# A change to a kernel

A Trainium2 kernel in raw Bass. Each change is traced through the code before it is run; then its result is given, and at the end why.

## The inputs

From the reference program:

~~~python
kernel_name = 'mk_hybrid_d2_jaxref_r8_2f08df'
~~~

The reference program's inputs, by name, type and shape:

~~~text
L0_attn_a_hidden_states: float32 [1, 1024, 256]
L0_attn_a_Wq: float32 [256, 256]
L0_attn_a_bq: float32 [256]
L0_attn_a_Wk: float32 [256, 256]
L0_attn_a_bk: float32 [256]
L0_attn_a_Wv: float32 [256, 256]
L0_attn_a_bv: float32 [256]
L0_attn_a_Wo: float32 [256, 256]
L0_attn_a_bo: float32 [256]
L0_attn_a_truth_gate: float32 [1]
L0_attn_a_balance_gate: float32 [1]
L0_attn_a_order_gate: float32 [1]
L0_attn_a_justice_gate: float32 [1]
L0_attn_a_harmony_gate: float32 [1]
L0_attn_b_Wq: float32 [256, 192]
L0_attn_b_Wk: float32 [256, 192]
L0_attn_b_Wv: float32 [256, 384]
L0_attn_b_Wa: float32 [256, 6]
L0_attn_b_Wb: float32 [256, 6]
L0_attn_b_Wg: float32 [256, 384]
L0_attn_b_Wo: float32 [384, 256]
L0_attn_b_conv_wq: float32 [192, 4]
L0_attn_b_conv_wk: float32 [192, 4]
L0_attn_b_conv_wv: float32 [384, 4]
L0_attn_b_A_log: float32 [6]
L0_attn_b_dt_bias: float32 [6]
L0_attn_b_norm_weight: float32 [64]
L0_ffn_W_up: float32 [1024, 256]
L0_ffn_W_gate: float32 [1024, 256]
L0_ffn_W_down: float32 [256, 1024]
L1_attn_a_key: float32 [2, 256, 256]
L1_attn_a_value: float32 [2, 256, 256]
L1_attn_a_Wqkv: float32 [768, 256]
L1_attn_a_Wproj: float32 [256, 256]
L1_attn_a_bproj: float32 [256]
L1_attn_b_Wqd: float32 [256, 64]
L1_attn_b_Wqu: float32 [64, 256]
L1_attn_b_Wqr: float32 [64, 1024]
L1_attn_b_Wkvd: float32 [256, 64]
L1_attn_b_Wku: float32 [64, 256]
L1_attn_b_Wvu: float32 [64, 256]
L1_attn_b_Wkr: float32 [256, 64]
L1_attn_b_Wo: float32 [256, 256]
L1_ffn_gate_w: float32 [8, 256]
L1_ffn_w_up: float32 [704, 256]
L1_ffn_w_gate: float32 [704, 256]
L1_ffn_w_down: float32 [256, 704]
L1_ffn_up_A: float32 [8, 16, 256]
L1_ffn_up_B: float32 [8, 704, 16]
L1_ffn_gate_A: float32 [8, 16, 256]
L1_ffn_gate_B: float32 [8, 704, 16]
L1_ffn_down_A: float32 [8, 16, 704]
L1_ffn_down_B: float32 [8, 256, 16]
~~~

## The kernel

This version passes the check below. Parts that the changes do not touch are left out, as marked.

~~~python
from contextlib import ExitStack
import numpy as np
import concourse.bass as bass
from concourse import mybir
F32 = mybir.dt.float32
BF16 = mybir.dt.bfloat16
U32 = mybir.dt.uint32
ALU = mybir.AluOpType
ACT = mybir.ActivationFunctionType
AX = mybir.AxisListType
P = 128
S = 1024
# ... lines 13 to 37 left out
        self.psum = self.ps("psum", [P, 8, HALF], F32)
# ... lines 39 to 55 left out
class Norm:
    PAIRS, BEHIND = NT // 2, 3
    def __init__(self, core, tag, scope, room=None):
        self.core, sem = core, lambda n: core.sem(f"{tag}_next_{n}")
# ... lines 60 to 65 left out
        core = self.core
# ... lines 67 to 76 left out
        core, two = self.core, slice(2 * p, 2 * p + 2)
# ... lines 78 to 85 left out
    def act(self, act):
        core = self.core
        def take(p):
            act.wait_ge(self.turned, p + 1)
            act.activation(core.XNT[:, :, 2 * p * P:(2 * p + 2) * P],
                           core.psum[:, p, :].rearrange("p (f n) -> p f n", f=KT), ACT.Copy).then_inc(self.taken, 1)
# ... lines 92 to 159 left out
        self.core, self.sources = core, sources
# ... lines 161 to 165 left out
        core, n = self.core, KT * DE // SLICES
# ... lines 167 to 171 left out
        self.half = core.sb("half_scales", [P, 2], F32, scope)
# ... lines 173 to 220 left out
def ternary_ffn(nc, core, tag, weights, loads):
    scale, ups, gates, downs = weights.scale, weights.ups, weights.gates, weights.downs
    X, XNT, psum = core.X, core.XNT, core.psum
# ... lines 224 to 227 left out
    with ExitStack() as tmp:
# ... lines 229 to 237 left out
        with nc.Block() as block:
# ... lines 239 to 267 left out
            def _(act):
                for half in range(NH2):
                    for k in range(KT):
                        act.activation(XP[:, 0, k, cols(half)], XNT[:, k, cols(half)], ACT.Copy).then_inc(x_high, 1)
                    for k in range(KT):
                        act.wait_ge(x_rest, half * KT + k + 1)
                        act.activation(XP[:, 1, k, cols(half)], xr[:, k, cols(half)], ACT.Copy).then_inc(x_mid, 1)
                for u in range(len(units) + 2):
# ... lines 276 to 281 left out
                    if 1 <= u <= len(units):
                        e, half = units[u - 1]
                        act.wait_ge(hid, u)
                        act.activation(HP[:, 0, e, cols(half)], h32[:, (u - 1) % 2, :], ACT.Copy).then_inc(h_high, 1)
                    if u >= 2:
                        e, half = units[u - 2]
                        act.wait_ge(h_rest, u - 1)
                        act.activation(HP[:, 1, e, cols(half)], hr[:, u % 2, :], ACT.Copy).then_inc(h_mid, 1)
# ... lines 290 to 332 left out
def attention_heads(nc, core, tag, causal, V, O, q_max, k_max, keys, queries, shift_row, exp_kw,
                    shift_dt, mask=None, head_loads=None, prep=None, rope=None, aside=None):
    psum, ident = core.psum, core.ident
# ... lines 336 to 363 left out
    with ExitStack() as tmp:
# ... lines 365 to 380 left out
        with nc.Block() as block:
# ... lines 382 to 566 left out
            def _(act):
                def keep_out(h):
# ... lines 569 to 571 left out
                    act.activation(oT[:, h % 2, :], psum[:, PVB, 0:D], ACT.Copy).then_inc(o_kept, 1)
# ... lines 573 to 611 left out
def attention16(nc, core, tag, early, wv_d, wo_d, biases, gates, pos_d, next_loads, aside=None):
    X, XNT, psum, ident = core.X, core.XNT, core.psum, core.ident
    sem = lambda n: core.sem(f"{tag}_{n}")
    wq, wk, first_loaded, _ = early
    with ExitStack() as tmp:
# ... lines 617 to 619 left out
        with ExitStack() as tmp2:
# ... lines 621 to 636 left out
            hi, r1, mid, lo = (sem(n) for n in ("high", "rest", "middle", "low"))
# ... lines 638 to 653 left out
            class Prep:
# ... lines 655 to 689 left out
                def act(act):
                    def keep_full(n, half):
                        which, f = ORDER[n] // 2, ORDER[n] % 2
                        act.wait_ge(qk_ready, NH2 * n + half + 1)
                        if n >= 2:
                            act.wait_ge(r1, n - 1)
                            act.wait_ge(hi, n - 1)
# ... lines 697 to 701 left out
                    def high(n):
                        act.wait_ge(full_done, NH2 * (n + 1))
                        act.activation(parts[:, ORDER[n], 0, :], full[:, n % 2, :], ACT.Copy).then_inc(hi, 1)
                    def middle(n):
                        act.wait_ge(r1, n + 1)
                        act.activation(parts[:, ORDER[n], 1, :], rest[:, n % 2, :], ACT.Copy).then_inc(mid, 1)
                    def keep_v(t):
                        act.wait_ge(v_ready, 2 * (t // 2) + 2)
                        act.activation(V[:, t, :, 0:HD], psum[:, 4 + t // 2, (t % 2) * D:(t % 2 + 1) * D].rearrange(
                            "p (h d) -> p h d", d=HD), ACT.Copy,
# ... lines 712 to 733 left out
                def split(eng, n):
                    eng.wait_ge(hi, n + 1)
                    if n >= 2:
                        eng.wait_ge(lo, n - 1)
# ... lines 738 to 741 left out
                def split_low(eng, n):
                    eng.wait_ge(mid, n + 1)
                    eng.tensor_tensor(parts[:, ORDER[n], 2, :], rest[:, n % 2, :], parts[:, ORDER[n], 1, :],
                                      ALU.subtract).then_inc(lo, 1)
# ... lines 746 to 775 left out
            class Stacks:
                @staticmethod
                def stack(sp, h):
# ... lines 779 to 787 left out
                    sp.wait_ge(hi, n + 1)
                    copies(QS, f, 0, ROWS_012, 3)
                    sp.wait_ge(hi, n + 2)
# ... lines 791 to 795 left out
                    sp.wait_ge(lo, n + 1)
                    copies(QS, f, 2, ROWS_0, 1)
                    sp.wait_ge(lo, n + 2)
# ... lines 799 to 821 left out
def project_out(nc, core, tag, O, wo, next_loads, tiles=KT, OT=None, xn=None):
    X, psum, ident = core.X, core.psum, core.ident
    turned, kept, ready, added = (core.sem(f"{tag}_{n}") for n in ("o_turned", "o_features", "proj", "added"))
    with ExitStack() as tmp:
        OT = core.sb("attended_features", [P, tiles, S], F32, tmp) if OT is None else OT
        norm = Norm(core, tag, tmp, xn)
        with nc.Block() as block:
# ... lines 829 to 852 left out
            def _(act):
                for n in range(NH2 * tiles):
                    half, f = n // tiles, n % tiles
                    act.wait_ge(turned, n + 1)
                    act.activation(OT[:, f, half * HALF:(half + 1) * HALF], psum[:, n % 4, :],
                                   ACT.Copy).then_inc(kept, 1)
# ... lines 859 to 866 left out
GH, GK, GV = 6, 32, 64
# ... lines 868 to 871 left out
T32, T16 = 32, 16
# ... lines 873 to 877 left out
NBT = 3
CB = GH * (S // P) // NBT
# ... lines 880 to 895 left out
def gated_delta(nc, core, tag, d, early):
    def keep_busy(pe, bank_of, n):
        for _ in range(n):
            pe.matmul(psum[:, bank_of, :], ident[:], XNT[:, 0, 0:HALF], start=True, stop=True)
    X, XNT, psum, ident = core.X, core.XNT, core.psum, core.ident
    sem = lambda n: core.sem(f"{tag}_{n}")
    with ExitStack() as tmp:
# ... lines 903 to 915 left out
        with ExitStack() as mid_scope:
# ... lines 917 to 922 left out
            outer = sbm("outer_products", [P, 2 * (T16 // 2) ** 2])
# ... lines 924 to 931 left out
            def compact_diagonals(act, pair):
                n, s = slot_of(2 * NT * pair)
                for q in range(4):
                    act.activation(AD[n][group(q), s:s + 2 * NT, :], EA[group(q), 2 * NT * pair:2 * NT * (pair + 1), group(q)],
                                   ACT.Copy).then_inc(compact[n], 1)
# ... lines 937 to 945 left out
            def diagonal(a):
                return a[:].rearrange("p (d r) -> p d r", d=2)[:, :, 0:T16 * T32].rearrange("p d (t j) -> p d t j", j=T32)
            def substitute(dve, n, steps):
                step = swept[n]
                a, t = diagonal(flat["minus_a_blocks"][n]), diagonal(flat["t_blocks"][n])
                if 0 in steps:
                    dve.wait_ge(t_eye, 16 * NG)
                    dve.wait_ge(laid[n], 1)
                for i in steps:
                    rows, cols = T16 - 1 - i, i + 1
                    prod = outer[:, 0:2 * rows * cols].rearrange("p (d t j) -> p d t j", d=2, j=cols)
                    if i:
                        dve.wait_ge(step, 2 * i)
                    dve.tensor_tensor(prod, a[:, :, i, i + 1:T16].unsqueeze(3).broadcast_to([P, 2, rows, cols]),
                                      t[:, :, i, 0:cols].unsqueeze(2).broadcast_to([P, 2, rows, cols]),
                                      ALU.mult).then_inc(step, 1)
                    dve.wait_ge(step, 2 * i + 1)
                    dve.tensor_tensor(t[:, :, i + 1:, 0:cols], t[:, :, i + 1:, 0:cols], prod,
                                      ALU.add).then_inc(step, 1)
                if T16 - 2 in steps:
                    dve.wait_ge(step, 2 * (T16 - 1))
# ... lines 967 to 977 left out
            with ExitStack() as tmp2:
# ... lines 979 to 982 left out
                with ExitStack() as tmp3:
# ... lines 984 to 998 left out
                    with nc.Block() as block:
# ... lines 1000 to 1053 left out
                        def _(act):
# ... lines 1055 to 1058 left out
                            for f in range(NF + 1):
# ... lines 1060 to 1062 left out
                                if f < NF:
                                    act.wait_ge(proj, f + 1)
                                    act.activation(Y[:, f, :], psum[:, 2 * (f % 2):2 * (f % 2) + 2, :
                                                                    ].rearrange("p a n -> p (a n)"),
                                                   ACT.Copy, scale=cw[:, f, TAPS - 1:TAPS]).then_inc(tapped, 1)
                                for t in GATES[f]:
                                    gate(t)
                                if f >= 1:
                                    for half in range(NH2):
                                        n = 2 * (f - 1) + half
                                        act.wait_ge(turned, n + 1)
                                        act.activation(YT[:, 4 * half:4 * half + 4, (f - 1) * P:f * P],
                                                       psum[:, 4 + n % 2, :].rearrange("p (t n) -> p t n", t=4),
                                                       ACT.Copy).then_inc(kept, 1)
                        @block.vector
                        def _(dve):
# ... lines 1079 to 1082 left out
                            dve.tensor_reduce(high_half[:], ident[:].rearrange("p (q a) -> p q a", a=T32)[:, :, T16:],
# ... lines 1084 to 1097 left out
                with ExitStack() as tmp3:
# ... lines 1099 to 1108 left out
                    with nc.Block() as block:
# ... lines 1110 to 1123 left out
                        def _(pe):
# ... lines 1125 to 1132 left out
                            keep_busy(pe, 7, 6)
                        @block.scalar
                        def _(act):
# ... lines 1136 to 1147 left out
                            act.activation(GT[:], psum[0:NT * GH, 2, 0:P], ACT.Copy).then_inc(gt_kept, 1)
# ... lines 1149 to 1199 left out
            with ExitStack() as tmp2:
# ... lines 1201 to 1215 left out
                with nc.Block() as block:
# ... lines 1217 to 1230 left out
                    def _(pe):
# ... lines 1232 to 1243 left out
                        def p_and_a(n):
# ... lines 1245 to 1250 left out
                            if n in (0, 2, 4):
                                keep_busy(pe, 2 + 2 * (n % 3), 1)
# ... lines 1253 to 1260 left out
                        for n in range(EACH):
                            if n == 2:
                                keep_busy(pe, 2, 1)
# ... lines 1264 to 1267 left out
                    def _(act):
                        def keep(n):
# ... lines 1270 to 1272 left out
                            act.activation(o[0:w, f, half * HALF:(half + 1) * HALF], psum[0:w, n % 2, :],
                                           ACT.Copy).then_inc(kept[0], 1)
# ... lines 1275 to 1320 left out
            TT = core.sb("t_inverse_transposed", [P, GH * NT, P], F32, mid_scope)
            nWT = core.sb("minus_w_features", [P, 2, S], F32, mid_scope)
            with ExitStack() as tmp2:
                sb2 = lambda n, shape, dt=F32: core.sb(n, shape, dt, tmp2)
                T64 = sb2("t_first_half", [P, GH * NT, P // 2])
                X32 = sb2("a_times_t", [P, NBT, CB, T32])
# ... lines 1327 to 1329 left out
                rows_placed, joined, y64_kept = ([sem(f"{n}_{b}") for b in range(NBT)] for n in
                                                 ("t_rows_placed", "other_blocks_joined", "y64_kept"))
                x_in, x_kept, y_in, w_in, w_kept = (sem(n) for n in ("x_in", "x_kept", "y_in", "w_in", "w_kept"))
                x64_in, x64_kept, y64_in = (sem(n) for n in ("x64_in", "x64_kept", "y64_in"))
                joined_first = sem("first_blocks_joined")
                W_OF = ((range(0, 4), P), (range(4, GH), QKW - P))
                chunks = lambda b: range(b * CB, (b + 1) * CB)
                blk = lambda b: slice(b * CB, (b + 1) * CB)
                bank = lambda b, i: psum[:, 2 * (b % BANKS) + i, 0:CB * T32].rearrange("p (c n) -> p c n", n=T32)
                last_half = lambda a, half: a[:, 2 * CB:].rearrange("p (h t) n -> p h t n", t=NT)[:, :, 4 * half:4 * half + 4]
                last_bank = lambda half: psum[:, 4 + half, :].rearrange("p (h t n) -> p h t n", t=4, n=P // 2)
                half_bank = lambda b: psum[:, 2 * (b % BANKS):2 * (b % BANKS) + 2, :].rearrange("p a (c n) -> p (a c) n", n=P // 2)[:, 0:CB]
                lo, hi = slice(0, P // 2), slice(P // 2, P)
                BANKS = 3
                def t_rows(q, c):
                    n, s = slot_of(c)
                    return AD[n][group(q), s, :]
                def t_columns(q, c):
                    n, s = slot_of(c)
                    return MA[n][group(q), s, :]
                X16 = lambda b: X32[:, b].rearrange("p c n -> p (c n)")
                sixteen = lambda a: a.rearrange("p (c n) -> p c n", n=T16)
                def keep_x16(act, b):
                    act.wait_ge(x16_in, b + 1)
                    act.activation(X16(b)[:, 0:CB * T16], psum[:, 2 * b, 0:CB * T16], ACT.Copy).then_inc(x16_kept, 1)
                def add_y16(dve, b):
                    n, s = slot_of(b * CB)
                    dve.wait_ge(y16_in, b + 1)
                    o = AD[n][:, s:s + CB, 0:T16]
                    dve.scalar_tensor_tensor(o, sixteen(psum[:, 2 * b + 1, 0:CB * T16]), high_half[:, 0:1], o,
                                             ALU.mult, ALU.add).then_inc(t32_done, 1)
                def place_rows(copy, b, **kw):
                    n, s = slot_of(b * CB)
                    for q in (0, 1):
                        copy(T64[group(q), blk(b), group(q)], AD[n][group(q), s:s + CB, :], **kw).then_inc(rows_placed[b], 1)
                def place_columns(copy, b, **kw):
                    n, s = slot_of(b * CB)
                    for q in range(4):
                        copy(TT[group(q), blk(b), group(q)], MA[n][group(q), s:s + CB, :], **kw).then_inc(columns_placed, 1)
                def join_first(copy, b, **kw):
                    copy(T64[group(1), blk(b), group(0)], bank(b, 0)[group(1)], **kw).then_inc(joined_first, 1)
                def join(copy, b, **kw):
                    for q in (0, 2):
                        copy(TT[group(q), blk(b), group(q + 1)], bank(b, 1)[group(q)], **kw).then_inc(joined[b], 1)
                with nc.Block() as block:
                    @block.tensor
                    def _(pe):
                        def w_features(f, half):
                            for b in (range(2), (2,))[f]:
                                pe.wait_ge(y64_kept[b], half + 1 if f else 1)
                                pe.wait_ge(joined[b], 2)
                                pe.wait_ge(columns_placed, 4 * b + 4)
                            if f:
                                pe.wait_ge(w_kept, half + 1)
                            for j in range(4):
                                t = 4 * half + j
                                for h in W_OF[f][0]:
                                    last = pe.matmul(psum[32 * (h % 4):32 * (h % 4) + 32, 6 + half, j * P:(j + 1) * P],
                                                     KBE[:, t, h, :], TT[:, h * NT + t, :], start=True, stop=True)
                            last.then_inc(w_in, 1)
                        def x16(b):
                            pe.wait_ge(t_turned[slot_of(b * CB)[0]], 1)
                            for i, c in enumerate(chunks(b)):
                                for q in range(4):
                                    last = pe.matmul(psum[group(q), 2 * b, i * T16:(i + 1) * T16], EA[group(q), c, group(q)],
                                                     t_rows(q, c)[:, 0:T16], start=True, stop=True)
                            last.then_inc(x16_in, 1)
                        def y16(b):
                            pe.wait_ge(t_turned[slot_of(b * CB)[0]], 2)
                            pe.wait_ge(x16_kept, b + 1)
                            for i, c in enumerate(chunks(b)):
                                for q in range(4):
                                    last = pe.matmul(psum[group(q), 2 * b + 1, i * T16:(i + 1) * T16], t_columns(q, c),
                                                     X16(b)[group(q), i * T16:(i + 1) * T16], start=True, stop=True)
                            last.then_inc(y16_in, 1)
                        def x32(b):
                            pe.wait_ge(t32_done, b + 1)
                            for i, c in enumerate(chunks(b)):
                                for q in (0, 2):
                                    last = pe.matmul(bank(b, 0)[group(q + 1), i], EA[group(q), c, group(q + 1)],
                                                     t_rows(q, c), start=True, stop=True)
                            last.then_inc(x_in, 1)
                        def y32(b):
                            pe.wait_ge(x_kept, 2 * (b + 1))
                            pe.wait_ge(t_turned[slot_of(b * CB)[0]], 3)
                            for i, c in enumerate(chunks(b)):
                                pe.matmul(bank(b, 0)[group(1), i], t_columns(1, c), X32[group(1), b, i],
                                          start=True, stop=True)
                            for i, c in enumerate(chunks(b)):
                                for q in (1, 3):
                                    last = pe.matmul(bank(b, 1)[group(q - 1), i], X32[group(q), b, i],
                                                     t_columns(q, c), start=True, stop=True)
                            last.then_inc(y_in, 1)
                        def x64_waits(b):
# ... lines 1424 to 1430 stand in the diff
                            if i == CB - 1:
                                last.then_inc(x64_in, 1)
                        def x64_last(half, i):
                            c = 2 * CB + NT * (i // 4) + 4 * half + i % 4
                            last = pe.matmul(last_bank(half)[hi, i // 4, i % 4], EA[lo, c, hi], T64[lo, c],
                                             start=True, stop=True)
                            if i == CB // 2 - 1:
# ... lines 1438 to 1443 stand in the diff
                            last = pe.matmul(half_bank(b)[lo, i], T64[hi, c], TT[hi, c, hi], start=True, stop=True)
                            if i == CB - 1:
                                last.then_inc(y64_in, 1)
                        def y64_last(half, i):
                            c = 2 * CB + NT * (i // 4) + 4 * half + i % 4
                            last = pe.matmul(last_bank(half)[lo, i // 4, i % 4], T64[hi, c], TT[hi, c, hi],
                                             start=True, stop=True)
                            if i == CB // 2 - 1:
                                last.then_inc(y64_in, 1)
                        pe.wait_ge(swept[0], T16)
                        keep_busy(pe, 6, kept_busy)
# ... lines 1455 to 1466 stand in the diff
                            x64(1, i)
                            y64(0, i)
                        x32(2)
                        y64_waits(1)
                        for i in range(CB):
                            y64(1, i)
                        y32(2)
# ... lines 1474 to 1488 stand in the diff
                    @block.scalar
                    def _(act):
                        def keep_w(f, half):
                            w = W_OF[f][1]
                            act.wait_ge(w_in, NH2 * f + half + 1)
                            act.activation(nWT[0:w, f, half * HALF:(half + 1) * HALF], psum[0:w, 6 + half, :],
                                           ACT.Copy, scale=-1.0).then_inc(w_kept, 1)
                        def keep_x32(b):
                            act.wait_ge(x_in, b + 1)
                            for q in (1, 3):
                                act.activation(X32[group(q), b], bank(b, 0)[group(q)], ACT.Copy).then_inc(x_kept, 1)
                        def keep_x64(b):
                            act.wait_ge(x64_in, b + 1)
                            act.activation(T64[hi, blk(b)], half_bank(b)[hi], ACT.Copy).then_inc(x64_kept, 1)
                        copy = dict(func=ACT.Copy)
                        compact_diagonals(act, 2)
                        for o in (T64[group(0), :, group(1)], TT[group(1), :, group(0)], TT[group(3), :, group(2)],
                                  TT[hi, :, lo]):
                            rows, _, n = o.shape
                            act.activation(o, core.ones_sq[P - rows:, 0:n].unsqueeze(1).broadcast_to([rows, GH * NT, n]),
                                           ACT.Copy, scale=0.0).then_inc(zeroed, 1)
                        for b in range(2):
                            keep_x16(act, b)
                        for b in range(2):
                            act.wait_ge(t32_done, b + 1)
                            place_rows(act.activation, b, **copy)
                            keep_x32(b)
                        for b in range(2):
                            act.wait_ge(y_in, b + 1)
                            join_first(act.activation, b, **copy)
# ... lines 1519 to 1529 stand in the diff
                        keep_w(0, 0)
                        keep_w(0, 1)
                        for half in range(2):
                            act.wait_ge(x64_in, 3 + half)
                            act.activation(last_half(T64, half)[hi], last_bank(half)[hi], ACT.Copy).then_inc(x64_kept, 1)
                        for half in range(NH2):
                            keep_w(1, half)
                    @block.vector
                    def _(dve):
                        lay_a_blocks(dve, 0)
                        substitute(dve, 0, range(T16 - 1))
# ... lines 1541 to 1553 stand in the diff
                            place_columns(dve.tensor_copy, b)
                        add_y16(dve, 2)
                        dve.wait_ge(t32_done, 3)
# ... lines 1557 to 1564 stand in the diff
                            dve.wait_ge(y64_in, 3 + half)
                            dve.tensor_copy(last_half(TT[:, :, hi], half)[lo], last_bank(half)[lo]).then_inc(y64_kept[2], 1)
            O = core.sb("delta_out", [P, NT, VWD], F32, mid_scope)
            wo = core.sb("delta_wo", [P, 3, D], F32, mid_scope)
            with ExitStack() as tmp2:
                sb2 = lambda n, shape, dt=F32: core.sb(n, shape, dt, tmp2)
                St = sb2("state", [P, 2, GV])
                SD = EA.rearrange("p c n -> p (c n)")[:, 0:16 * GV].rearrange("p (a f h n) -> p a f h n", a=2, f=2, h=4)
                own = sb2("own_block", [P, 4, GV])
                U = sb2("u", [P, 2, VWD])
                spare = EA.rearrange("p c n -> p (c n)")[:, 16 * GV:]
                sq = spare[:, 0:2 * VWD].rearrange("p (a n) -> p a n", a=2)
                ms, rr = (spare[:, a:a + NT * GH].rearrange("p (t h) -> p t h", h=GH)
                          for a in (2 * VWD, 2 * VWD + NT * GH))
                squared, summed, ms_done, rooted, rr_done, scaled = (sem(n) for n in (
                    "o_squared", "o_square_sums", "o_mean_squares", "o_rms", "o_inverse_rms", "o_normed"))
                s0, u_in, u_kept, s_in, s_done, o_in, o_kept = (sem(n) for n in
                    ("state_zeroed", "u_in", "u_kept", "s_in", "s_done", "o_in", "o_kept"))
                blocked, own_in = sem("state_blocked"), sem("own_loaded")
                WID = ((P, 4), (QKW - P, 2))
                with nc.Block() as block:
                    @block.sync
                    def _(sp):
                        sp.dma_start(own[:].rearrange("p a n -> p (a n)"), d["own"]).then_inc(own_in, 16)
                        sp.dma_start(wo[:], d["wo"].rearrange("(k p) n -> p k n", p=P)).then_inc(wload, 16)
                        sp.wait_ge(wload, 16)
                    @block.tensor
                    def _(pe):
                        def by_state(o, lhsT, t):
                            for f, (w, nh) in enumerate(WID):
                                last = pe.matmul(o[:, f * 4 * GV:(f * 4 + nh) * GV], lhsT[0:w, f, t * P:(t + 1) * P],
                                                 SD[0:w, t % 2, f, 0:nh, :].rearrange("p a n -> p (a n)"),
                                                 start=False, stop=(f == 1), skip_group_check=True)
                            return last
                        def u_from_v(t):
                            if t >= 2:
                                pe.wait_ge(u_kept, t - 1)
                            for h in range(GH):
                                pe.matmul(psum[:, t % 2, h * GV:(h + 1) * GV], TT[:, h * NT + t, :], BV[:, t, h, :],
                                          start=(h == 0), stop=False, skip_group_check=True)
                        u_from_v(0)
                        keep_busy(pe, 7, 1)
                        for t in range(NT):
                            pe.wait_ge(blocked, 2 * t + 2)
                            by_state(psum[:, t % 2, 0:VWD], nWT, t).then_inc(u_in, 1)
                            if t + 1 < NT:
                                u_from_v(t + 1)
                            pe.wait_ge(u_kept, t + 1)
                            for h in range(GH):
                                rows = slice(32 * (h % 4), 32 * (h % 4) + 32)
                                last = pe.matmul(psum[rows, 4 + t % 2, (h // 4) * GV:(h // 4 + 1) * GV], KD[:, t, h, :],
                                                 U[:, t % 2, h * GV:(h + 1) * GV], start=True, stop=True)
                            last.then_inc(s_in, 1)
                            if t >= 2:
                                pe.wait_ge(o_kept, t - 1)
                            for h in range(GH):
                                pe.matmul(psum[:, 2 + t % 2, h * GV:(h + 1) * GV], PT[:, h * NT + t, :],
                                          U[:, t % 2, h * GV:(h + 1) * GV], start=(h == 0), stop=False,
                                          skip_group_check=True)
                            by_state(psum[:, 2 + t % 2, 0:VWD], QET, t).then_inc(o_in, 1)
                    @block.vector
                    def _(dve):
                        def mean_squares(t):
                            dve.wait_ge(squared, t + 1)
                            dve.reduce_sum(ms[:, t], sq[:, t % 2].rearrange("p (h c) -> p h c", c=GV), AX.X).then_inc(summed, 1)
                            dve.wait_ge(summed, t + 1)
                            dve.tensor_scalar(ms[:, t], ms[:, t], 1.0 / GV, RMS_EPS, ALU.mult, ALU.add).then_inc(ms_done, 1)
                        def norm_and_gate(t):
                            by_head = O[:, t].rearrange("p (h c) -> p h c", c=GV)
                            dve.wait_ge(rooted, t + 1)
                            dve.reciprocal(rr[:, t], ms[:, t]).then_inc(rr_done, 1)
                            dve.wait_ge(rr_done, t + 1)
                            dve.wait_ge(o_kept, t + 1)
                            dve.tensor_tensor(by_head, by_head, rr[:, t].unsqueeze(2).broadcast_to([P, GH, GV]),
                                              ALU.mult).then_inc(scaled, 1)
                            dve.wait_ge(scaled, t + 1)
                            dve.tensor_tensor(O[:, t], O[:, t], SG[:, t], ALU.mult)
                        dve.memset(St[:], 0.0).then_inc(s0, 1)
                        dve.memset(SD[:], 0.0).then_inc(blocked, 2)
                        dve.wait_ge(s0, 1)
# ... lines 1645 to 1673 left out
                    def _(act):
                        for t in range(NT):
# ... lines 1676 to 1679 left out
                            act.activation(O[:, t, :], psum[:, 2 + t % 2, 0:VWD], ACT.Copy).then_inc(o_kept, 1)
                            act.wait_ge(ms_done, t + 1)
                            act.activation(ms[:, t], ms[:, t], ACT.Sqrt).then_inc(rooted, 1)
            project_out(nc, core, tag, O, wo, None, tiles=3,
                        OT=PT[:].rearrange("p c n -> p (c n)")[:, 0:3 * S].rearrange("p (f n) -> p f n", f=3),
                        xn=TT[:].rearrange("p c n -> p (c n)")[:, 0:NT * D].rearrange("p (t n) -> p t n", t=NT))
NX = 8
RANK = 16
TOPK = 2
# ... lines 1689 to 1718 left out
def routed_ffn(nc, core, tag, w, router_loaded, loaded, all_loaded, next_loads, out_dram=None):
    X, XNT, psum, ident = core.X, core.XNT, core.psum, core.ident
    sem = lambda n: core.sem(f"{tag}_{n}")
    with ExitStack() as tmp:
        sb = lambda n, shape, dt=F32: core.sb(n, shape, dt, tmp)
        MASK = sb("expert_mask", [P, TOPK, S])
        CB = sb("weight_rows", [P, TOPK, S])
# ... lines 1726 to 1728 left out
        with ExitStack() as tmp2:
# ... lines 1730 to 1755 left out
            with nc.Block() as block:
# ... lines 1757 to 1831 left out
                def _(act):
# ... lines 1833 to 1835 left out
                    for o in (MASK, CB):
                        for k in range(TOPK):
                            for half in range(NH2):
                                act.wait_ge(turned, n + 1)
                                act.activation(o[:, k, half * HALF:(half + 1) * HALF], psum[:, 4 + n % 2, :],
                                               ACT.Copy).then_inc(kept, 1)
# ... lines 1842 to 1848 left out
                def _(dve):
# ... lines 1850 to 1895 left out
                    for i, (p, k) in enumerate(steps):
                        half, f = pairs[p]
                        dve.wait_ge(up_in, 2 * i + 2)
                        for rows, _, cols in tiles(p):
                            last = dve.tensor_tensor(gc[rows, i % 2, :], psum[rows, 2 * (p % BUF) + 1, :], CB[rows, k, cols],
# ... lines 1901 to 1985 left out
def latent_attention(nc, core, tag, d, early, next_loads):
    X, XNT, psum, ident = core.X, core.XNT, core.psum, core.ident
# ... lines 1988 to 1990 left out
    with ExitStack() as tmp:
# ... lines 1992 to 1994 left out
        with ExitStack() as tmpA:
# ... lines 1996 to 2028 left out
            class Prep:
# ... lines 2030 to 2073 left out
                def act(act):
                    for half in range(NH2):
                        act.wait_ge(l_in, half + 1)
                        act.activation(L[:, cols(half)], psum[:, half, :], ACT.Copy).then_inc(l_out, 1)
                    for half in range(NH2):
                        act.wait_ge(kr_cs, half + 1)
                        act.activation(moved[:, half, :], t[RD:, half, :], ACT.Copy).then_inc(kr_moved, 1)
# ... lines 2081 to 2083 left out
                    for b in range(2):
                        act.activation(Kb[0:RD, b, :], K[0:RD, 0, :], ACT.Copy).then_inc(kr_copied, 1)
                @staticmethod
                def keep_plain(act, u):
                    out, _, f = PLAIN[u]
                    for half in range(NH2):
                        act.wait_ge(f_in, 4 * (u // 2) + 2 * half + u % 2 + 1)
                        act.activation(out[:, f, cols(half)], psum[:, 2 * (u % 2) + half, :], ACT.Copy).then_inc(f_kept, 1)
                @staticmethod
                def act_last(act, move_rope):
                    act.activation(K[0:RD, 1, :], K[0:RD, 0, :], ACT.Copy).then_inc(kr_copied, 1)
# ... lines 2095 to 2097 left out
                    for b in range(4):
                        act.wait_ge(v_in, 2 * b + 2)
                        act.activation(V[:, 2 * b:2 * b + 2, :, 0:HD], psum[:, b, :].rearrange(
                            "p (a h d) -> p a h d", a=2, d=HD), ACT.Copy).then_inc(v_kept, 1)
# ... lines 2102 to 2146 left out
            class Rope:
# ... lines 2148 to 2165 left out
                def act(act, h, half):
# ... lines 2167 to 2169 left out
                    act.activation(moved[:, i % 3, :], t[RD:, i % 3, :], ACT.Copy).then_inc(shifted, 1)
# ... lines 2171 to 2253 left out
        core = Core(nc, ctx)
# ... lines 2255 to 2340 left out
~~~

## The check

Each version is built for the chip and then run in the instruction-level simulator with its race detector on. The run must end, and the outputs must be finite and agree with the reference within bounds. A version can fail by a data race, a semaphore race, a deadlock, NaN or inf, wrong values, a read of memory that it has not written, or a refusal by the build. The simulator fills memory that was never written with NaN and refuses most reads of bytes that still belong to an earlier tile. The race detector takes semaphore waits and drains, with what follows from them, as order. Queue order serves between TensorE's matmuls and transposes, except in the row-tile case below; on another engine it does not order a compute instruction's write after an earlier compute instruction's read, whatever the distance. It also counts as data races, when nothing orders them, two engines on one PSUM bank and 32-partition quadrant, reads included; two matmuls from different row tiles of one tiling mode into one bank and quadrant; and two Pool instructions in which different Q7 cores both read or both write the same 16 partitions, the cores being counted from each operand's start partition. A wait on an engine's compute instruction covers its earlier compute instructions. Most reads of SBUF or PSUM bytes last written under another tensor's name are refused, padding included.

## Change 1, to the kernel above

~~~diff
--- before.py
+++ after.py
@@ -1424,7 +1424,6 @@
                             pe.wait_ge(zeroed, 4)
                             pe.wait_ge(rows_placed[b], 2)
                             pe.wait_ge(joined_first, b + 1)
-                            pe.wait_ge(joined[b], 2)
                         def x64(b, i):
                             c = b * CB + i
                             last = pe.matmul(half_bank(b)[hi, i], EA[lo, c, hi], T64[lo, c], start=True, stop=True)
@@ -1438,6 +1437,7 @@
                                 last.then_inc(x64_in, 1)
                         def y64_waits(b):
                             pe.wait_ge(x64_kept, b + 1)
+                            pe.wait_ge(joined[min(b, 2)], 2)
                             pe.wait_ge(columns_placed, 4 * min(b, 2) + 4)
                         def y64(b, i):
                             c = b * CB + i
@@ -1455,12 +1455,15 @@
                         for stage in (x16, y16, x32, y32):
                             for b in range(2):
                                 stage(b)
-                                keep_busy(pe, 6, 2 if stage in (x16, y16) else 1)
+                                if b == 1 or stage in (x16, y16):
+                                    keep_busy(pe, 6, 1)
                         x16(2)
+                        keep_busy(pe, 6, 1)
                         x64_waits(0)
                         for i in range(CB):
                             x64(0, i)
                         y16(2)
+                        keep_busy(pe, 6, 1)
                         x64_waits(1)
                         y64_waits(0)
                         for i in range(CB):
@@ -1474,15 +1477,13 @@
                         w_features(0, 0)
                         w_features(0, 1)
                         x64_waits(2)
-                        for i in range(CB // 2):
-                            x64_last(0, i)
-                        y64_waits(2)
-                        for i in range(CB // 2):
-                            x64_last(1, i)
-                            y64_last(0, i)
-                        y64_waits(3)
-                        for i in range(CB // 2):
-                            y64_last(1, i)
+                        for half in range(2):
+                            for i in range(CB // 2):
+                                x64_last(half, i)
+                        for half in range(2):
+                            y64_waits(2 + half)
+                            for i in range(CB // 2):
+                                y64_last(half, i)
                         for half in range(NH2):
                             w_features(1, half)
                         keep_busy(pe, 0, kept_busy // 2)
@@ -1519,11 +1520,9 @@
                             join(act.activation, b, **copy)
                         keep_x16(act, 2)
                         keep_x64(0)
-                        keep_x64(1)
-                        act.wait_ge(y64_in, 1)
-                        act.activation(TT[lo, blk(0), hi], half_bank(0)[lo], ACT.Copy).then_inc(y64_kept[0], 1)
                         act.wait_ge(t32_done, 3)
                         place_rows(act.activation, 2, **copy)
+                        keep_x64(1)
                         keep_x32(2)
                         act.wait_ge(y_in, 3)
                         join_first(act.activation, 2, **copy)
@@ -1541,13 +1540,13 @@
                         turn_t_blocks(dve, 0)
                         dve.wait_ge(compact[1], 4)
                         lay_a_blocks(dve, 1)
-                        substitute(dve, 1, range(0, 6))
+                        substitute(dve, 1, range(0, 4))
                         add_y16(dve, 0)
-                        substitute(dve, 1, range(6, 11))
+                        substitute(dve, 1, range(4, 8))
                         add_y16(dve, 1)
                         dve.wait_ge(t32_done, 2)
                         turn_rows(dve, 0)
-                        substitute(dve, 1, range(11, T16 - 1))
+                        substitute(dve, 1, range(8, T16 - 1))
                         turn_t_blocks(dve, 1)
                         dve.wait_ge(t_turned[0], 3)
                         for b in range(2):
@@ -1557,8 +1556,9 @@
                         turn_rows(dve, 1)
                         dve.wait_ge(t_turned[1], 3)
                         place_columns(dve.tensor_copy, 2)
-                        dve.wait_ge(y64_in, 2)
-                        dve.tensor_copy(TT[lo, blk(1), hi], half_bank(1)[lo]).then_inc(y64_kept[1], 1)
+                        for b in range(2):
+                            dve.wait_ge(y64_in, b + 1)
+                            dve.tensor_copy(TT[lo, blk(b), hi], half_bank(b)[lo]).then_inc(y64_kept[b], 1)
                         dve.wait_ge(y_in, 3)
                         join(dve.tensor_copy, 2)
                         for half in range(2):
~~~

### Trace

1. Hunks in order.
 - `x64_waits` loses `pe.wait_ge(joined[b], 2)`. It guards PE writes to `half_bank(b)[hi]`, banks 2b and 2b+1, partitions 64-127.
 - `y64_waits` gains `joined[min(b, 2)]`.
 - The `keep_busy` counts on bank 6 change, with single calls after `x16(2)` and `y16(2)`.
 - The tail now issues both `x64_last` halves (banks 4 and 5, hi) before any `y64_last`.
 - ACT: `keep_x64(1)` moves after `place_rows(2)`, and the copy of `y64_in` 1 leaves ACT.
 - DVE: the `substitute` splits become 0-3, 4-7 and 8-14.
 - DVE takes both `y64` copies for b = 0 and 1.

2. Bank map. `CB = GH * (S // P) // NBT` = 6 * 8 // 3 = 16, and `BANKS = 3`. `bank(b, i)` is bank 2(b%3)+i, columns 0 to 511 (16 chunks of 32). `half_bank(b)` has 16 chunks of 64 columns over two banks: chunks 0-7 in bank 2b, chunks 8-15 in bank 2b+1. So `x64(0, i)` writes bank 0 for i = 0..7 and bank 1 for i = 8..15, on partitions 64-127 (quadrants 2 and 3).

3. What did the removed wait cover? `join` does `for q in (0, 2): copy(TT[group(q), blk(b), group(q + 1)], bank(b, 1)[group(q)], **kw).then_inc(joined[b], 1)`. For b = 0 the second copy reads bank 1, partitions 64-95, which is quadrant 2. That is the quadrant `x64(0, 8)` writes. `y32(0)` put its result there: `bank(b, 1)[group(q - 1), i]` with q = 3.

4. Does another wait still order the b = 0 pair? ACT runs, per b, `act.wait_ge(y_in, b + 1)`, `join_first(act.activation, b, **copy)`, then `join(act.activation, b, **copy)`. PE before `x64(0, 0)` now waits for `zeroed` 4, `rows_placed[0]` 2 and `joined_first` 1.
 - `zeroed` and `place_rows` come earlier on ACT than the joins.
 - `joined_first` reaches 1 when `join_first(0)` completes, which is the ACT instruction before `join(0)`. It covers ACT work before it, nothing after it.

 None of the three reaches the read of bank 1 quadrant 2.

5. Could an earlier PE wait carry it? Before `x64_waits(0)` PE runs `x16(2)`, which waits on `t_turned[slot_of(32)[0]]` at 1. That count comes from DVE's turning of the second slot's blocks. The body of the turning is left out, but the printed DVE lines before it wait on `compact[1]`, `y16_in`, `t32_done` and the sweep; their ACT sources (`compact_diagonals`, `keep_x16`) precede the joins. The added `keep_busy(pe, 6, 1)` has no wait. So no printed line orders the read before the write.

6. Where does the moved wait act? `y64_waits(0)` contains `joined[0]` ≥ 2, but PE issues it after `for i in range(CB): x64(0, i)`, `y16(2)` and `x64_waits(1)`. That is 8 writes into bank 1 too late. In the earlier version `joined[0]` at 2 stood before the first `x64(0, i)`.

7. So the pair is: ACT `join(0)` q = 2 reading PSUM bank 1, partitions 64-95, and PE `x64(0, 8)` to `x64(0, 15)` writing bank 1, partitions 64-127. It is a write after an unordered read, and also two engines on one bank and quadrant. The Trainium skill's PSUM page says the hardware does not arbitrate such an access, and that accesses are to be guarded by bank and quadrant. If PE is early, `TT` also receives `x64` partial results instead of the `y32` block.

8. b = 1: `x64_waits(1)` asks for `joined_first` 2, which does not cover `join(1)`. However `y64_waits(0)` also stands before the `x64(1, i)` loop and asks for `x64_kept` ≥ 1. `keep_x64(0)` follows `join(1)` on ACT, so its completion covers the bank 3 reads. This place closes.

9. b = 2: `join(dve.tensor_copy, 2)` reads bank 5, quadrants 0 and 2, on DVE. `x64_waits(2)` holds `joined_first` 3, from ACT, and `rows_placed[2]`. The `w_features(0, ...)` calls wait on `y64_kept[0]`, `y64_kept[1]` and the columns, all before the DVE join. The new tail issues `x64_last(1, i)`, into bank 5 hi, ahead of `y64_waits(2)`. In the old tail the same function's wait stood in `x64_waits(2)`. This is a second unordered pair, in quadrant 2 of bank 5. `x64_last(0, i)` writes bank 4 hi; `join_first(2)` reads quadrant 1 there and `x_kept` already covered the q = 3 read, so that half is clean.

10. Deadlock question. ACT stops at `act.wait_ge(t32_done, 3)` after `keep_x64(0)`. `t32_done` 3 comes from `add_y16(dve, 2)`, which needs `y16(2)`, which needs `x16_kept` 3; `keep_x16(act, 2)` is before the stop. PE reaches `y16(2)` after `x64(0)` without needing `keep_x64(1)`. Then `x64(1)` and `y64(0)` need `rows_placed[1]`, `columns_placed` 4 and `joined[0]`, all given. `x32(2)` needs `t32_done` 3, and `y64_waits(1)` needs `x64_kept` 2 from `keep_x64(1)`, placed before `keep_x32(2)`. The chain ends.

11. DVE: its `y64_in` 1 and 2 waits come after `place_columns(..., 2)`, and PE's `y64(0)` and `y64(1)` need only columns 4 and 8. `y_in` 3 comes from `y32(2)`, needing `x_kept` 6, which ACT supplies without DVE's `y64` copies. No cycle.

12. `substitute` splits: 0-3, 4-7 and 8-14 cover 0 to 14 once; `0 in steps` and `14 in steps` fire once each. `add_y16(dve, 0)` earlier only waits on `y16_in`, fed by PE work on the first slot. `y64_waits(3)` reads `joined[2]` and `columns_placed` 12, both in range.

13. The `y64` copies on DVE read banks 0-3 lo; the next printed write to bank 0 is `keep_busy(pe, 0, ...)` after `w_features(1, ...)`, whose wait on `y64_kept[2]` covers DVE's earlier copies. This closes.

14. Weighing: the forecast is a data race, met first at bank 1 quadrant 2 between ACT's `join(0)` and PE's `x64(0, 8)`, with bank 5 as a second one. The missing order holds on every schedule, since no wait joins the two. Wrong values in `TT` are a possible consequence, ranked below.

Verdict before the run: it fails with a data race (chance of passing: 4 in 100).

### Result

The version failed with a data race.

~~~text
PsumBankConflict: PSUM bank conflict (core 0): PE WRITE(psum) and the earlier Activation READ(psum) both use PSUM bank 1, partitions 64-95, and nothing orders them: the earlier instruction is Activation instruction #405 and engine PE is only synchronized with Activation instructions through #403.
Prior Instruction I-7803 : ACT Activation out=[dt.float32@t_inverse_transposed_234_set+393312:[[6144, 32], [128, 16], [1, 32]]] in=[dt.float32@psum_set+262656:[[4096, 32], [1, 512]], 0, 1, 0] func=ActivationFunctionType.Copy  update:S[gd_other_blocks_joined_0_247]++1
Current Instruction I-7448 :  PE Matmult out=[dt.float32@psum_set+262656:[[4096, 64], [1, 64]]] in=[dt.float32@t_first_half_236_set+512:[[3072, 64], [1, 64]], dt.float32@arena_12_set+1088:[[7440, 64], [1, 64]]] start_tensor_calc=True stop_tensor_calc=True tile_size=(64, 64) tile_position=(0, 64) 
~~~

## Trying a fix

Steps 3 to 7 found it: I-7803 is `join(0)` with q = 2, #405 on Activation, and I-7448 is `x64(0, 8)`; PE knows Activation only through #403. Only upper-bank writes need `joined`, so the wait belongs at their start. Step 9's bank 5 needs `joined[2]` likewise.

~~~diff
--- before.py
+++ after.py
@@ -1426,4 +1426,6 @@
                             pe.wait_ge(joined_first, b + 1)
                         def x64(b, i):
+                            if i == CB // 2:
+                                pe.wait_ge(joined[b], 2)
                             c = b * CB + i
                             last = pe.matmul(half_bank(b)[hi, i], EA[lo, c, hi], T64[lo, c], start=True, stop=True)
@@ -1431,4 +1433,6 @@
                                 last.then_inc(x64_in, 1)
                         def x64_last(half, i):
+                            if half == 1 and i == 0:
+                                pe.wait_ge(joined[2], 2)
                             c = 2 * CB + NT * (i // 4) + 4 * half + i % 4
                             last = pe.matmul(last_bank(half)[hi, i // 4, i % 4], EA[lo, c, hi], T64[lo, c],
~~~

Chunk 8 is the first in bank 2b+1, so both joins finish before PE writes there; bank 2b was released by `x_kept`. `x64_last(1, 0)` waits for the DVE join before bank 5. No cycle appears: `join(2)` needs `y_in` 3 and the first two `y64_in` counts, all issued earlier by PE. The risk left is a fault hidden behind this one, in the moved DVE copies or left-out lines, which seems small. Chance of passing: 88 in 100.

The patched version passed the check.

The run confirms that the reported conflict is gone; the patched version was not run on a chip. The patch cures the fault: the waits stand before the first bank 1 and bank 5 writes of the `x64` stage, and for b = 0 chunks 0 to 7 may still overlap `join(0)`. For b = 1 the wait adds no order, as step 8 shows. The bank 5 wait was not tested alone. "Only upper-bank writes need `joined`" holds for the `x64` stage alone: `y64` reads `TT[hi, c, hi]` in every chunk, part of which `join` writes, and so needs it too.

## Why change 1 failed

The deciding rule is the check's: two engines on one PSUM bank and quadrant need an order, reads included. Before the change, `pe.wait_ge(joined[b], 2)` in `x64_waits` gave it, ahead of every `x64(b, i)`. A wait on `joined_first` covers ACT only up to that instruction. The PSUM page adds that colliding reads mostly return wrong data, so on a chip the copied values would likely be wrong where the accesses overlap (not run).

The trace in hindsight. The forecast was right. Steps 3, 4 and 6 decided it, and the message confirms the exact pair.

Step 11 is too narrow in "`y64(0)` and `y64(1)` need only columns 4 and 8": `y64_waits` also asks for `x64_kept` 1 and 2 and for `joined[0]` and `joined[1]` at 2, and `x32(2)` between them asks for `t32_done` 3. Its conclusion of no cycle is not harmed by the printed lines.

Step 5 rested on left-out lines of the turning; the message settles that doubt. Step 9's second race in bank 5 was not reached by the failing run; the patched version orders it with `joined[2]` before `x64_last(1, 0)`.

To carry over. When a semaphore wait is moved later on the TensorE queue, list every PSUM bank and quadrant whose readers it covered, and check that each matmul writing there that is now issued before it is still ordered after those reads by another wait, as step 8 does; a wait on an earlier instruction of the reading engine does not cover the later read.
